# Filler matmuls on TensorE in the edge loop of the GNN kernel, between the third weight layer and the segment sums

A Trainium2 kernel in raw Bass, reviewed for correctness before it was run.

## The reference

~~~python
import numpy as np
import jax
import jax.numpy as jnp
def _softmax(x, axis=-1):
    return jax.nn.softmax(x, axis=axis)
def _gelu(x):
    return jax.nn.gelu(x, approximate=True)
def _silu(x):
    return jax.nn.silu(x)
def _sigmoid(x):
    return jax.nn.sigmoid(x)
def _layernorm(x, axis=-1, eps=1e-05):
    m = jnp.mean(x, axis=axis, keepdims=True)
    v = jnp.var(x, axis=axis, keepdims=True)
    return (x - m) / jnp.sqrt(v + eps)
def _scatter_add(tgt, idx, src, axis=0):
    return tgt.at[idx].add(src)
def _segment_sum(src, seg, n):
    return jax.ops.segment_sum(src, seg, n)
kernel_name = 'mk_gnn_preln_d1_gnn_r8_450712'
def setup_inputs(seed: int=0):
    np.random.seed(seed)
    _w = jnp.asarray
    def _rec_inputs():
        import jax
        import jax.numpy as jnp
        _gk = jax.random.key(seed)
        x = -0.000202 + 1 * jax.random.normal(jax.random.fold_in(_gk, 1), (12500, 128), jnp.float32)
        src = jax.random.randint(jax.random.fold_in(_gk, 2), (200000,), 0, 12500, jnp.int32)
        dst = jnp.minimum((12500 * jax.random.uniform(jax.random.fold_in(_gk, 3), (200000,)) ** 2.0).astype(jnp.int32), 99999)
        _o = jnp.argsort(dst, stable=True)
        src = src[_o]
        dst = dst[_o]
        edge_attr_4 = -0.0005303 + 1.00001 * jax.random.normal(jax.random.fold_in(_gk, 12), (200000, 4), jnp.float32)
        edge_weight = jax.random.uniform(jax.random.fold_in(_gk, 13), (200000,), jnp.float32, 0.0, 5.99999)
        node_vec1 = jax.random.uniform(jax.random.fold_in(_gk, 14), (12500, 1), jnp.float32, 0.0, 1)
        return (x, src, dst, edge_attr_4, edge_weight, node_vec1)
    x, src, dst, edge_attr_4, edge_weight, node_vec1 = _rec_inputs()
    def _L0_gnn_setup():
        import jax, jax.numpy as jnp
        import numpy as np
        N_NODES = 6250
        N_EDGES = 62500
        MUL = 32
        NUM_RBF = 8
        CUTOFF = 6.0
        def _forward(node_input, node_attr, edge_sh_attr, edge_scalar_distances, edge_src, edge_dst, sc_ws, sc_wv, lin1_ws, lin1_wv, fc_w1, fc_w2, fc_w3, lin2_ws, lin2_wv, alpha_w):
            N = node_input.shape[0]
            dt = node_input.dtype
            d = edge_scalar_distances[:, None]
            freqs = jnp.arange(1, NUM_RBF + 1, dtype=dt) * (jnp.pi / CUTOFF)
            fd = d * freqs
            small = jnp.abs(fd) < 1e-06
            safe_fd = jnp.where(small, jnp.ones_like(fd), fd)
            rbf = jnp.where(small, jnp.ones_like(fd), jnp.sin(safe_fd) / safe_fd)
            cut = (d <= CUTOFF).astype(dt) * (0.5 * (jnp.cos(jnp.pi * d / CUTOFF) + 1.0))
            rbf = cut * rbf
            h = jax.nn.silu(rbf @ fc_w1 / jnp.sqrt(jnp.asarray(NUM_RBF, dt)))
            h = jax.nn.silu(h @ fc_w2 / jnp.sqrt(jnp.asarray(64.0, dt)))
            weight = h @ fc_w3 / jnp.sqrt(jnp.asarray(64.0, dt))
            w00, w01, w10, w11 = jnp.split(weight, 4, axis=1)
            x_s = node_input[:, :MUL]
            x_v = node_input[:, MUL:].reshape(N, MUL, 3)
            a = node_attr
            def fctp(xs, xv, ws, wv, n_in):
                inv = 1.0 / jnp.sqrt(jnp.asarray(n_in, dt))
                s = xs @ ws * a * inv
                v = jnp.einsum('nim,io->nom', xv, wv) * a[:, :, None] * inv
                return (s, v)
            sc_s, sc_v = fctp(x_s, x_v, sc_ws, sc_wv, MUL)
            l1_s, l1_v = fctp(x_s, x_v, lin1_ws, lin1_wv, MUL)
            gs = l1_s[edge_src]
            gv = l1_v[edge_src]
            sh0 = edge_sh_attr[:, 0:1]
            sh1 = edge_sh_attr[:, 1:4]
            o00 = w00 * gs * sh0
            o01 = w01[:, :, None] * gs[:, :, None] * sh1[:, None, :]
            o10 = w10[:, :, None] * gv * sh0[:, :, None]
            o11 = w11 * (jnp.einsum('ecm,em->ec', gv, sh1) / jnp.sqrt(jnp.asarray(3.0, dt)))
            msg_s = jnp.concatenate([o00, o11], axis=1)
            msg_v = jnp.concatenate([o01, o10], axis=1)
            cnt = jax.ops.segment_sum(jnp.ones((edge_dst.shape[0],), dt), edge_dst, num_segments=N)
            cnt = jnp.clip(cnt, 1.0)[:, None]
            agg_s = jax.ops.segment_sum(msg_s, edge_dst, num_segments=N) / cnt
            agg_v = jax.ops.segment_sum(msg_v, edge_dst, num_segments=N) / cnt[:, :, None]
            inv2 = 1.0 / jnp.sqrt(jnp.asarray(2 * MUL, dt))
            l2_s = agg_s @ lin2_ws * a * inv2
            l2_v = jnp.einsum('nim,io->nom', agg_v, lin2_wv) * a[:, :, None] * inv2
            alpha = jnp.tanh(agg_s @ alpha_w * a * inv2)
            out_s = sc_s + alpha * l2_s
            out_v = sc_v + alpha[:, :, None] * l2_v
            return jnp.concatenate([out_s, out_v.reshape(N, 3 * MUL)], axis=1)
        key = jax.random.key(seed)
        ks = jax.random.split(key, 16)
        f = jnp.float32
        return {'node_input': jax.random.normal(ks[0], (N_NODES, 4 * MUL), dtype=f), 'node_attr': jnp.ones((N_NODES, 1), dtype=f), 'edge_sh_attr': jax.random.normal(ks[1], (N_EDGES, 4), dtype=f), 'edge_scalar_distances': jax.random.uniform(ks[2], (N_EDGES,), dtype=f, minval=0.1, maxval=CUTOFF), 'edge_src': jax.random.randint(ks[3], (N_EDGES,), 0, N_NODES, dtype=jnp.int32), 'edge_dst': jax.random.randint(ks[4], (N_EDGES,), 0, N_NODES, dtype=jnp.int32), 'sc_ws': jax.random.normal(ks[5], (MUL, MUL), dtype=f), 'sc_wv': jax.random.normal(ks[6], (MUL, MUL), dtype=f), 'lin1_ws': jax.random.normal(ks[7], (MUL, MUL), dtype=f), 'lin1_wv': jax.random.normal(ks[8], (MUL, MUL), dtype=f), 'fc_w1': jax.random.normal(ks[9], (NUM_RBF, 64), dtype=f), 'fc_w2': jax.random.normal(ks[10], (64, 64), dtype=f), 'fc_w3': jax.random.normal(ks[11], (64, 4 * MUL), dtype=f), 'lin2_ws': jax.random.normal(ks[12], (2 * MUL, MUL), dtype=f), 'lin2_wv': jax.random.normal(ks[13], (2 * MUL, MUL), dtype=f), 'alpha_w': jax.random.normal(ks[14], (2 * MUL, 1), dtype=f) * 0.1}
    _L0_gnn_all = _L0_gnn_setup()
    _L0_gnn_in = {k: v for k, v in _L0_gnn_all.items() if k in ('sc_ws', 'sc_wv', 'lin1_ws', 'lin1_wv', 'fc_w1', 'fc_w2', 'fc_w3', 'lin2_ws', 'lin2_wv', 'alpha_w')}
    del _L0_gnn_all
    return {'x': x, 'src': src, 'dst': dst, 'edge_attr_4': edge_attr_4, 'edge_weight': edge_weight, 'node_vec1': node_vec1, 'L0_gnn_sc_ws': _L0_gnn_in['sc_ws'], 'L0_gnn_sc_wv': _L0_gnn_in['sc_wv'], 'L0_gnn_lin1_ws': _L0_gnn_in['lin1_ws'], 'L0_gnn_lin1_wv': _L0_gnn_in['lin1_wv'], 'L0_gnn_fc_w1': _L0_gnn_in['fc_w1'], 'L0_gnn_fc_w2': _L0_gnn_in['fc_w2'], 'L0_gnn_fc_w3': _L0_gnn_in['fc_w3'], 'L0_gnn_lin2_ws': _L0_gnn_in['lin2_ws'], 'L0_gnn_lin2_wv': _L0_gnn_in['lin2_wv'], 'L0_gnn_alpha_w': _L0_gnn_in['alpha_w']}
def reference(x, src, dst, edge_attr_4, edge_weight, node_vec1, L0_gnn_sc_ws, L0_gnn_sc_wv, L0_gnn_lin1_ws, L0_gnn_lin1_wv, L0_gnn_fc_w1, L0_gnn_fc_w2, L0_gnn_fc_w3, L0_gnn_lin2_ws, L0_gnn_lin2_wv, L0_gnn_alpha_w):
    import jax
    import jax.numpy as jnp
    def _L0_gnn_ref(node_input, node_attr, edge_sh_attr, edge_scalar_distances, edge_src, edge_dst, sc_ws, sc_wv, lin1_ws, lin1_wv, fc_w1, fc_w2, fc_w3, lin2_ws, lin2_wv, alpha_w):
        import jax, jax.numpy as jnp
        import numpy as np
        N_NODES = 6250
        N_EDGES = 62500
        MUL = 32
        NUM_RBF = 8
        CUTOFF = 6.0
        def _forward(node_input, node_attr, edge_sh_attr, edge_scalar_distances, edge_src, edge_dst, sc_ws, sc_wv, lin1_ws, lin1_wv, fc_w1, fc_w2, fc_w3, lin2_ws, lin2_wv, alpha_w):
            N = node_input.shape[0]
            dt = node_input.dtype
            d = edge_scalar_distances[:, None]
            freqs = jnp.arange(1, NUM_RBF + 1, dtype=dt) * (jnp.pi / CUTOFF)
            fd = d * freqs
            small = jnp.abs(fd) < 1e-06
            safe_fd = jnp.where(small, jnp.ones_like(fd), fd)
            rbf = jnp.where(small, jnp.ones_like(fd), jnp.sin(safe_fd) / safe_fd)
            cut = (d <= CUTOFF).astype(dt) * (0.5 * (jnp.cos(jnp.pi * d / CUTOFF) + 1.0))
            rbf = cut * rbf
            h = jax.nn.silu(rbf @ fc_w1 / jnp.sqrt(jnp.asarray(NUM_RBF, dt)))
            h = jax.nn.silu(h @ fc_w2 / jnp.sqrt(jnp.asarray(64.0, dt)))
            weight = h @ fc_w3 / jnp.sqrt(jnp.asarray(64.0, dt))
            w00, w01, w10, w11 = jnp.split(weight, 4, axis=1)
            x_s = node_input[:, :MUL]
            x_v = node_input[:, MUL:].reshape(N, MUL, 3)
            a = node_attr
            def fctp(xs, xv, ws, wv, n_in):
                inv = 1.0 / jnp.sqrt(jnp.asarray(n_in, dt))
                s = xs @ ws * a * inv
                v = jnp.einsum('nim,io->nom', xv, wv) * a[:, :, None] * inv
                return (s, v)
            sc_s, sc_v = fctp(x_s, x_v, sc_ws, sc_wv, MUL)
            l1_s, l1_v = fctp(x_s, x_v, lin1_ws, lin1_wv, MUL)
            gs = l1_s[edge_src]
            gv = l1_v[edge_src]
            sh0 = edge_sh_attr[:, 0:1]
            sh1 = edge_sh_attr[:, 1:4]
            o00 = w00 * gs * sh0
            o01 = w01[:, :, None] * gs[:, :, None] * sh1[:, None, :]
            o10 = w10[:, :, None] * gv * sh0[:, :, None]
            o11 = w11 * (jnp.einsum('ecm,em->ec', gv, sh1) / jnp.sqrt(jnp.asarray(3.0, dt)))
            msg_s = jnp.concatenate([o00, o11], axis=1)
            msg_v = jnp.concatenate([o01, o10], axis=1)
            cnt = jax.ops.segment_sum(jnp.ones((edge_dst.shape[0],), dt), edge_dst, num_segments=N)
            cnt = jnp.clip(cnt, 1.0)[:, None]
            agg_s = jax.ops.segment_sum(msg_s, edge_dst, num_segments=N) / cnt
            agg_v = jax.ops.segment_sum(msg_v, edge_dst, num_segments=N) / cnt[:, :, None]
            inv2 = 1.0 / jnp.sqrt(jnp.asarray(2 * MUL, dt))
            l2_s = agg_s @ lin2_ws * a * inv2
            l2_v = jnp.einsum('nim,io->nom', agg_v, lin2_wv) * a[:, :, None] * inv2
            alpha = jnp.tanh(agg_s @ alpha_w * a * inv2)
            out_s = sc_s + alpha * l2_s
            out_v = sc_v + alpha[:, :, None] * l2_v
            return jnp.concatenate([out_s, out_v.reshape(N, 3 * MUL)], axis=1)
        return _forward(node_input, node_attr, edge_sh_attr, edge_scalar_distances, edge_src, edge_dst, sc_ws, sc_wv, lin1_ws, lin1_wv, fc_w1, fc_w2, fc_w3, lin2_ws, lin2_wv, alpha_w)
    h = jnp.maximum(_layernorm(x, axis=-1), 0.0)
    x = x + _L0_gnn_ref(h, node_vec1, edge_attr_4, edge_weight, src, dst, L0_gnn_sc_ws, L0_gnn_sc_wv, L0_gnn_lin1_ws, L0_gnn_lin1_wv, L0_gnn_fc_w1, L0_gnn_fc_w2, L0_gnn_fc_w3, L0_gnn_lin2_ws, L0_gnn_lin2_wv, L0_gnn_alpha_w)
    return x
_drawn_inputs = setup_inputs
def setup_inputs(seed=0):
    import zlib
    import numpy as np
    out = dict(_drawn_inputs(seed))
    spreads = {}
    factors = {}
    for name, (base, spread) in spreads.items():
        noise = np.random.default_rng([zlib.crc32(name.encode()), seed]).standard_normal(out[name].shape)
        drawn = base * np.exp(spread * noise) if base else spread * noise
        out[name] = jnp.asarray(drawn.astype(out[name].dtype))
    for name, factor in factors.items():
        out[name] = (out[name] * factor).astype(out[name].dtype)
    return out
~~~

## The kernel before

This version passed the check below.

Parts that the change does not touch are left out, as marked.

~~~python
from contextlib import ExitStack
from dataclasses import dataclass
import numpy as np
import concourse.bass as bass
from concourse import mybir
F32 = mybir.dt.float32
I32 = mybir.dt.int32
ALU = mybir.AluOpType
ACT = mybir.ActivationFunctionType
AX_X = mybir.AxisListType.X
P = 128
NODES, DIM = 12500, 128
EDGES = 200000
MUL, RBF, HID = 32, 8, 64
CUTOFF = 6.0
EPS = 1e-5
TILES = 6
GROUP = TILES * P
SLOTS = 4
QUAD = SLOTS * GROUP
ITERS = EDGES // QUAD
assert EDGES - ITERS * QUAD <= GROUP
SEGS = 16
SEG = QUAD // SEGS
UNIT = 2 * SEG
UNITS = QUAD // (2 * UNIT)
EDGES_PAD = (ITERS + 2) * QUAD
GROUPS = (ITERS + 1) * SLOTS
OFFSET = [u * GROUP for u in range(SLOTS)]
PAIRS = TILES // 2
META = 5 * TILES
HALVES = 2
NEAR = P // HALVES
HALF_GROUP = GROUP // HALVES
assert HALF_GROUP == UNIT == PAIRS * P
NO_NODE = 1 << 20
RING = 3
NBLK = -(-NODES // P)
NB = 4
STEPS = NBLK // NB
REST = NBLK - STEPS * NB
REST_ROWS = [min(P, NODES - (STEPS * NB + j) * P) for j in range(REST)]
MSG = 8 * MUL
assert REST == 2 and NB == 4
assert STEPS % RING == 0 and (ITERS - 2 - STEPS) % RING == 0 and NB == 2 * REST
COUNT, COLS = MSG, MSG + 1
ALPHA, L2 = 0, 1 + DIM
EARLY = 22
EARLY0 = 42
PLAIN = EARLY0 - 3 - STEPS
TAIL = NBLK - EARLY * NB
PAIR = 2
assert EARLY0 % RING == 0 and PLAIN % RING == 0 and (EARLY - 1) % RING == 0
assert EARLY0 + EARLY == ITERS - 1 and TAIL == 2 * NB + REST
LAST_ROWS = 112
assert PAIRS * LAST_ROWS >= EDGES - ITERS * QUAD and EDGES - ITERS * QUAD <= HALF_GROUP
WINDOW_STEPS = (9, 14, 19)
WIDEST_STEP = 20
SPAN = 4 * CUTOFF
TINY = 2e-5 / SPAN
FAR = 65536.0 / SPAN
ROUND = 1.5 * 2 ** 23
TURN = float(np.nextafter(np.float32(2 * np.pi), np.float32(0)))
# ... lines 64 to 79 left out
def gnn_kernel(nc, x, src, dst, sh, dist, node_vec, sc_ws, sc_wv, lin1_ws, lin1_wv,
               fc_w1, fc_w2, fc_w3, lin2_ws, lin2_wv, alpha_w, out):
    lin_table = nc.dram_tensor("lin_table", [NODES, DIM], F32, kind="Internal").ap()
    near_table = nc.dram_tensor("near_table", [GROUPS * P], F32, kind="Internal").ap()
    skip_table = nc.dram_tensor("skip_table", [NODES, DIM], F32, kind="Internal").ap()
    key_table = nc.dram_tensor("key_table", [GROUPS * GROUP], F32, kind="Internal").ap()
# ... lines 86 to 92 left out
    GB = len(group_blocks())
# ... lines 94 to 105 left out
    with ExitStack() as top:
        def sb(name, shape, dt=F32, ctx=top):
            return ctx.enter_context(nc.sbuf_tensor(name, shape, dt))
# ... lines 109 to 111 left out
        w1 = sb("w1", [P, SEGS // 2, P])
        w2 = sb("w2", [P, P])
        w3 = sb("w3", [P, 2, P])
        w_sc = sb("w_sc", [P, DIM])
        w_lin2 = sb("w_lin2", [P, 2, L2])
# ... lines 117 to 133 left out
        passes_i = sb("passes_i", [1, 1], I32)
        src_ix = sb("src_ix", [P, RING, SLOTS, TILES], I32)
        OB = 3
        lin_out = sb("lin_out", [P, OB, NB, DIM])
        lin_stored = [top.enter_context(nc.semaphore(f"lin_stored{b}")) for b in range(OB)]
        with ExitStack() as st:
            def s1(name, shape, dt=F32):
                return sb(name, shape, dt, st)
            def sem(name):
                return st.enter_context(nc.semaphore(name))
            XB, HB = 6, 3
# ... lines 145 to 182 left out
            psT = st.enter_context(nc.psum_tensor("psT", [P, 2, NB * P], F32))
            psN = st.enter_context(nc.psum_tensor("psN", [P, 2, NB, DIM], F32))
            psW = st.enter_context(nc.psum_tensor("psW", [P, 512], F32))
            psA = st.enter_context(nc.psum_tensor("psA", [P, 512], F32))
# ... lines 187 to 204 left out
            AGG = (NBLK + 1) * COLS
            PIECES = STEPS - 3
            WEIGHT_STEPS = STEPS - 5
# ... lines 208 to 212 left out
            with nc.Block() as block:
                @block.sync
                def _(sp):
# ... lines 216 to 227 left out
                    def weights():
# ... lines 229 to 231 left out
                        for half in range(2):
                            rows = slice(half * HID, (half + 1) * HID)
                            yield w2[rows, rows], fc_w2
                            yield w3[rows, half, :], fc_w3
                        yield w_sc_m[0:MUL, 0:MUL], sc_ws
                        yield w_lin2_m[0:HID, 0, 1:1 + MUL], lin2_ws
# ... lines 238 to 381 left out
                def _(dve):
# ... lines 383 to 466 left out
                    def near_turns():
                        dve.wait_ge(turns_spread, 1)
                        dve.tensor_scalar(near_end[:], psA[:, 2 * P:2 * P + 1], float(NEAR), None, ALU.mult).then_inc(place_step, 1)
                        dve.tensor_scalar(near_at[:], psA[:, 2 * P:2 * P + 1], -1.0, float(NEAR), ALU.add, ALU.mult).then_inc(place_step, 1)
                    for w in (w_lin1, w_sc_m, w1, w2, w_lin2_m, w3):
                        dve.memset(w[:], 0.0).then_inc(weights_zeroed, 1)
                    stats(0)
# ... lines 474 to 516 left out
                    dve.tensor_scalar(w1[:], w1[:], per_harmonic[:, 0:1], float(-CUTOFF / (SPAN * np.pi)), ALU.mult, ALU.mult).then_inc(const_step, 1)
                    dve.tensor_scalar(w3[:], w3[:], float(HID ** -0.5), None, ALU.mult).then_inc(const_step, 1)
        passes = nc.values_load(passes_i[0:1, 0:1], min_val=1, max_val=-(-NODES // NEAR) * NBLK + 1)
        with ExitStack() as st:
# ... lines 521 to 523 left out
            def sem(name):
                sems.append(st.enter_context(nc.semaphore(name)))
# ... lines 526 to 528 left out
            assert GB == 3
            harm = s2("harm", [P, RING, SLOTS, 4 * TILES])
            key_of = s2("key_of", [P, RING, SLOTS, TILES])
            near_at_node = s2("near_at_node", [P, RING, SLOTS])
            lin_g = s2("lin_g", [P, SLOTS * TILES, DIM])
            dist_in = s2("dist_in", [P, RING, SEG])
            far = s2("far", [P, SEG])
# ... lines 536 to 551 left out
            h2 = s2("h2", [P, 2, UNIT])
            onehot = s2("onehot", [P, SLOTS, TILES, NEAR])
            lin_sh = s2("lin_sh", [P, TILES, 3, MUL])
            dot = s2("dot", [P, 2, TILES, MUL])
            lin_sh0 = s2("lin_sh0", [P, 2, TILES, DIM])
            w_s = s2("w_s", [P, TILES, MUL])
            msg = s2("msg", [P, 2, TILES, MSG + 1])
            early_l2 = s2("early_l2", [P, NB // PAIR, PAIR, L2])
            early_pre = s2("early_pre", [P, NB])
# ... lines 561 to 566 left out
            ps_skip = st.enter_context(nc.psum_tensor("ps_skip", [P, NB * P], F32))
            ps_early = ps_skip[:, 0:PAIR * L2].rearrange("p (b c) -> p b c", c=L2)
            ps_h1 = st.enter_context(nc.psum_tensor("ps_h1", [P, 512], F32))
            ps_h2 = st.enter_context(nc.psum_tensor("ps_h2", [P, 512], F32))
            ps_w = st.enter_context(nc.psum_tensor("ps_w", [P, 8 * P], F32))
            ps_near = st.enter_context(nc.psum_tensor("ps_near", [P, 512], F32))
            ps_sums = st.enter_context(nc.psum_tensor("ps_sums", [P, 512], F32))
            ps_meta = st.enter_context(nc.psum_tensor("ps_meta", [P, 512], F32))
# ... lines 575 to 612 left out
            def w_part(u, i):
                return w_sb[:, u % 2, :].rearrange("p (t w c) -> p t w c", t=TILES, c=MUL)[:, :, i, :]
            def held(i):
                return slice(0, TILES, HALVES) if isinstance(i, int) and i == ITERS else slice(0, TILES)
            def landed(s, u):
                if isinstance(s.i, int) and s.i == ITERS:
                    return 16 * (TILES * ITERS + PAIRS)
                return 16 * (TILES * RING * s.full + TILES * (s.phase + 1))
            def wait_rows(eng, s, u):
                eng.wait_ge(gathered[u], landed(s, u))
            def slot_tiles(s, u):
                return lin_g[:, u * TILES:(u + 1) * TILES]
            def loads(s):
                return 16 * (s.full + 1)
# ... lines 627 to 630 left out
            def ps_key(u):
                return ps_slot(u)[:, 4 * TILES:]
            def harm_col(t):
                return 4 * (t % HALVES * PAIRS + t // HALVES)
            def sh_vec(u):
                in_psum = ps_slot(u)[:, 0:4 * TILES].rearrange("p (t m) -> p t m", m=4)
                return in_psum[:, :, 1:4].unsqueeze(3).to_broadcast([P, TILES, 3, MUL])
            def lin_s(s, u):
                return slot_tiles(s, u)[:, :, 0:MUL]
            def lin_v(s, u):
                return slot_tiles(s, u)[:, :, MUL:].rearrange("p t (m c) -> p t m c", m=3)
            REST_X = 16 * REST
            SKIP_STORES = 16 * (REST + STEPS)
# ... lines 644 to 647 left out
            KEY_STEPS = HALVES
            NEAR_FIRST, NEAR_PER = GB + 3, 2
            NEAR_STEPS = [NEAR_FIRST + NEAR_PER * (b + 1) for b in range(GB)]
# ... lines 651 to 658 left out
            def spread_m(ap):
                return ap.unsqueeze(2).to_broadcast([P, TILES, 3, MUL])
            assert [s.num for s in sems] == list(range(sems[0].num, sems[0].num + len(sems)))
            with nc.Fori(0, passes):
                nc.sync.sem_clear(range(sems[0].num, sems[0].num + len(sems)))
                nc.all_engine_barrier()
                with nc.Block() as block:
                    @block.sync
                    def _(sp):
# ... lines 668 to 672 left out
                        def load_key(s):
                            sp.dma_start(key_of[:, s.phase], key_table[edges(s.i)].rearrange("(u p t) -> p u t", u=SLOTS, t=TILES)).then_inc(key_in[s.phase], 16)
                        def load_near(s):
                            sp.dma_start(near_at_node[:, s.phase], near_table[bass.ds(s.i * (SLOTS * P), SLOTS * P)].rearrange("(u p) -> p u", p=P),
# ... lines 677 to 704 left out
                        def store_keys(b):
                            n = group_blocks()[b][1]
                            sp.wait_ge(near_step, NEAR_STEPS[b])
                            sp.dma_start(near_table[b * P * P:(b * P + n) * P].rearrange("(g e) -> g e", e=P), near_key[0:n, b, :]).then_inc(near_out, 16)
                            sp.wait_ge(key_step, KEY_STEPS * (b + 1))
                            sp.dma_start(key_table[b * P * GROUP:(b * P + n) * GROUP].rearrange("(g e) -> g e", e=GROUP),
                                         key_all[0:n, b % 2, :]).then_inc(key_out[b], 16)
                        store_keys(0)
                        sp.wait_ge(near_out, 16)
                        sp.wait_ge(key_out[0], 16)
                        load_key(turn_of(0))
                        load_near(turn_of(0))
                        load_dist(turn_of(1))
                        for b in range(1, GB):
                            store_keys(b)
                        sp.wait_ge(near_out, 16 * GB)
                        for b in range(1, GB):
                            sp.wait_ge(key_out[b], 16)
                        load_key(turn_of(1))
                        load_near(turn_of(1))
                        load_harm(turn_of(1))
                        load_dist(turn_of(2))
                        def body(s, share=False, early=False, store=False):
                            if share and not isinstance(s.i, int):
                                sp.wait_ge(rows_stored, REST_X + 16 * (s.i - 1))
                                load_step(s.i - 1)
                            if early:
                                load_early(s)
                            at_least(sp, msg_ready, s.i * SLOTS)
                            load_src(s.ahead(2))
                            sp.wait_ge(quot_ready, s.i + 1)
                            load_dist(s.ahead(3))
                            load_harm(s.ahead(2))
                            load_key(s.ahead(2))
                            load_near(s.ahead(2))
                            if share:
                                store_skip(s.i)
                            if store:
                                store_early(s.ahead(-1))
                        body(turn_of(0), share=True)
                        with sp.Fori(0, STEPS // RING) as t:
                            for k in range(RING):
                                body(turn_in(t, 1, k), share=True)
                        with sp.Fori(0, PLAIN // RING) as t:
                            for k in range(RING):
                                body(turn_in(t, 1 + STEPS, k))
                        for i in range(1 + STEPS + PLAIN, EARLY0):
                            body(turn_of(i))
                        body(turn_of(EARLY0), early=True)
                        with sp.Fori(0, (EARLY - 1) // RING) as t:
                            for k in range(RING):
                                body(turn_in(t, EARLY0 + 1, k), early=True, store=True)
                        store_early(turn_of(EARLY0 + EARLY - 1))
                        sp.wait_ge(gathered[0], landed(turn_of(ITERS), 0))
                        sp.wait_ge(gathered[SLOTS - 1], landed(turn_of(ITERS - 1), SLOTS - 1))
                        sp.wait_ge(src_in[0], src_loads(turn_of(RING * (ITERS // RING))))
                        load_src(turn_of(0))
                        for c in range(RING):
                            last = turn_of(ITERS - (ITERS - c) % RING)
                            sp.wait_ge(src_in[c], src_loads(last) + (0 if c else 16))
                            sp.wait_ge(key_in[c], loads(last))
                            sp.wait_ge(harm_in[c], loads(last))
                            sp.wait_ge(near_in[c], loads(last))
                            sp.wait_ge(dist_landed[c], loads(turn_of(ITERS + 1 - (ITERS + 1 - c) % RING)))
                        sp.wait_ge(x_landed, REST_X + 16 * STEPS)
                        for c in range(RING):
                            sp.wait_ge(early_in[c], 16 * len(range(c, EARLY, RING)))
                        sp.wait_ge(rows_stored, SKIP_STORES + 16 * EARLY)
                    @block.gpsimd
                    def _(pool):
                        def gather(s, u, first=False):
                            if not first:
                                if u == 0:
                                    pool.wait_ge(src_in[s.phase], src_loads(s))
                                pool.wait_ge(near_ready, s.i * SLOTS + u - SLOTS + 1)
                                pool.nop(nofuse=True)
                            rows = slice(0, LAST_ROWS if isinstance(s.i, int) and s.i == ITERS else P)
                            tiles = range(TILES)[held(s.i)]
                            for k, t in enumerate(tiles):
                                if not first and k == 2:
                                    pool.wait_ge(h2_done, s.i * SLOTS + u)
                                    pool.nop(nofuse=True)
                                if not first and k == 4:
                                    pool.wait_ge(sums_ready, s.i * SLOTS + u - SLOTS + 1)
                                    pool.nop(nofuse=True)
                                col = t % HALVES * PAIRS + t // HALVES
                                pool.indirect_dma_start(
                                    slot_tiles(s, u)[rows, t, :], None, lin_table,
                                    bass.IndirectOffsetOnAxis(ap=src_ix[rows, s.phase, u, col:col + 1], axis=0)).then_inc(gathered[u], 16)
                        for b in range(OB):
                            pool.wait_ge(lin_stored[b], 16 * (len(range(b, STEPS, OB)) + (REST if b == STEPS % OB else 0)))
                        for u in range(SLOTS):
                            gather(turn_of(0), u, first=True)
                        with pool.Fori(0, (ITERS - 2) // RING) as t:
                            for k in range(RING):
                                for u in range(SLOTS):
                                    gather(turn_in(t, 1, k), u)
                        for u in range(SLOTS):
                            gather(turn_of(ITERS - 1), u)
                        gather(turn_of(ITERS), 0)
                        for u in range(SLOTS):
                            pool.wait_ge(gathered[u], landed(turn_of(ITERS if u == 0 else ITERS - 1), u))
                        pool.dma_reset()
                    @block.tensor
                    def _(pe):
                        def layer1(i, k):
                            i, k = i + k // UNITS, k % UNITS
                            if k == 0:
                                pe.wait_ge(rbf_ready, i + 1)
                            at_least(pe, h1_ready, i * UNITS + k)
                            rows = slice(k * 4 * RBF, (k + 1) * 4 * RBF)
                            for part in range(2):
                                mm = pe.matmul(ps_h1[:, part * SEG:(part + 1) * SEG], w1[rows, 2 * k + part, :], rbf[rows, :],
                                               start=True, stop=True)
                            mm.then_inc(h1_done, 1)
                        def layer2(i, k, first=False):
                            i, k = i + k // UNITS, k % UNITS
                            if first:
                                pe.wait_ge(h1_ready, k + 1)
                            at_least(pe, h2_ready, i * UNITS + k)
                            pe.matmul(ps_h2[:, 0:UNIT], w2[:], h1[:, k % 2, :], start=True, stop=True).then_inc(h2_done, 1)
                        def layer3(i, u):
                            i, u = i + u // SLOTS, u % SLOTS
                            if isinstance(i, int) and (i == ITERS or (i == 0 and u == 0)):
                                pe.wait_ge(h2_ready, i * UNITS + u + 1)
                            at_least(pe, w_copied, i * SLOTS + u)
                            cols = h2[:, u % 2, :].rearrange("p (c j) -> p j c", j=PAIRS)
                            for j in range(PAIRS):
                                mm = pe.matmul(ps_w[:, 2 * j * P:(2 * j + 2) * P], cols[:, j, :], w3[:], start=True, stop=True)
                            mm.then_inc(w_ready, 1)
                        def near_layer(i, u):
                            n = i * SLOTS + u
                            pe.wait_ge(msg_ready, n + 1)
                            if isinstance(i, int) and i == ITERS:
                                pe.wait_ge(near_copied, n)
                            for j in range(PAIRS):
                                for half in range(1 if isinstance(i, int) and i == ITERS else HALVES):
                                    t = j * HALVES + half
                                    mm = pe.matmul(ps_near[half * NEAR:(half + 1) * NEAR, 0:MSG + 1], onehot[:, u, t, :], msg[:, u % 2, t, :],
                                                   start=(j == 0), stop=(j == PAIRS - 1))
                            mm.then_inc(near_ready, 1)
                        def segment_sum(i, u):
                            n = i * SLOTS + u
                            pe.wait_ge(near_copied, n + 1)
                            if not last_group(i):
                                pe.wait_ge(agg_ready, n + 1)
                            pe.matmul(ps_nodes(i), far_hot[:, u, :], near_sums[:, u % 2, :], start=True, stop=True).then_inc(sums_ready, 1)
                        def turn_early(n, k):
                            if isinstance(n, int) and n == 0 and k == 0:
                                pe.wait_ge(skip_ready, STEPS + 1)
                            else:
                                pe.wait_ge(early_kept, early_pairs(n, k))
                            for b in range(PAIR):
                                for c in range(2):
                                    mm = pe.transpose(ps_skip[:, (2 * b + c) * P:(2 * b + c + 1) * P], early_block(n, PAIR * k + b)[:, c * P:(c + 1) * P], ident[:])
                            mm.then_inc(early_turned, 1)
                        def apply_early(n, k):
                            pe.wait_ge(early_copied, early_pairs(n, k) + 1)
                            for b in range(PAIR):
                                for c in range(2):
                                    mm = pe.matmul(ps_early[:, b, :], sumT[:, (2 * b + c) * P:(2 * b + c + 1) * P], w_lin2[:, c, :], start=(c == 0), stop=(c == 1))
                            mm.then_inc(early_done, 1)
                        def turn_rows(i):
                            pe.wait_ge(centered, i + 1)
                            at_least(pe, skip_ready, i)
                            for b, rows in skip_rows(i):
                                mm = pe.transpose(ps_skip[:, b * P:b * P + rows], rows_in[0:rows, b, :], ident[0:rows, 0:rows])
                            mm.then_inc(rows_turned, 1)
                        def skip_layer(i):
                            pe.wait_ge(hT_ready, i + 1)
                            for b, rows in skip_rows(i):
                                mm = pe.matmul(ps_skip[0:rows, b * P:(b + 1) * P], hT_in[:, b * P:b * P + rows], w_sc[:], start=True, stop=True)
                            mm.then_inc(sc_done, 1)
                        layer1(0, 0)
                        layer1(0, 1)
                        layer2(0, 0, first=True)
                        layer1(0, 2)
                        layer2(0, 1, first=True)
                        layer3(0, 0)
                        def body(i, share=False, early=False, finish=False, last=False):
                            for u in range(SLOTS):
                                if share and u == 1:
                                    turn_rows(i)
                                if not last or u + 3 <= SLOTS:
                                    layer1(i, u + 3)
                                if not last or u + 2 <= SLOTS:
                                    layer2(i, u + 2)
                                layer3(i, u + 1)
                                if u > 0:
                                    segment_sum(i, u - 1)
                                elif not isinstance(i, int) or i > 0:
                                    segment_sum(i - 1, SLOTS - 1)
                                near_layer(i, u)
                                if share and u == 1:
                                    skip_layer(i)
                                if finish and u == 0:
                                    apply_early(i - 1 - EARLY0, 1)
                                if early and u == 1:
                                    turn_early(i - EARLY0, 0)
                                if early and u == 2:
                                    apply_early(i - EARLY0, 0)
                                if early and u == 3:
                                    turn_early(i - EARLY0, 1)
                        body(0, share=True)
                        with pe.Fori(1, STEPS + 1) as i:
                            body(i, share=True)
                        with pe.Fori(STEPS + 1, EARLY0) as i:
                            body(i)
                        for i in range(EARLY0, EARLY0 + EARLY):
                            body(i, early=True, finish=i > EARLY0)
                        body(ITERS - 1, finish=True, last=True)
                        segment_sum(ITERS - 1, SLOTS - 1)
                        near_layer(ITERS, 0)
                        segment_sum(ITERS, 0)
                    @block.scalar
                    def _(act):
                        def distances(s):
                            act.wait_ge(dist_landed[s.phase], loads(s))
                            at_least(act, quot_ready, s.i)
                            act.activation(far[:], dist_in[:, s.phase], ACT.Abs, scale=float(1 / SPAN)).then_inc(far_step, 1)
                        def sines(i):
                            act.wait_ge(frac_ready, i + 1)
                            act.activation(frac[:], frac[:], ACT.Sin, scale=TURN).then_inc(sine_ready, 1)
                            act.wait_ge(sine_ready, i + 1)
                            act.activation(frac[:, 1, :], frac[:, 1, :], ACT.Square).then_inc(square_ready, 1)
                        def silu1(i, k):
                            i, k = i + k // UNITS, k % UNITS
                            act.wait_ge(h1_done, i * UNITS + k + 1)
                            act.activation(h1[:, k % 2, :], ps_h1[:, 0:UNIT], ACT.Silu,
                                           scale=float(RBF ** -0.5)).then_inc(h1_ready, 1)
                        def silu2(i, k):
                            i, k = i + k // UNITS, k % UNITS
                            act.wait_ge(h2_done, i * UNITS + k + 1)
                            act.activation(h2[:, k % 2, :], ps_h2[:, 0:UNIT], ACT.Silu,
                                           scale=float(HID ** -0.5)).then_inc(h2_ready, 1)
                        def scale_lin(s, u):
                            s, u = s.ahead(u // SLOTS), u % SLOTS
                            n = s.i * SLOTS + u
                            wait_rows(act, s, u)
                            if u == 0:
                                act.wait_ge(harm_in[s.phase], loads(s))
                            at_least(act, w_read, n - 1)
                            for j in range(TILES)[held(s.i)]:
                                last = act.activation(lin_sh0[:, u % 2, j, :], slot_tiles(s, u)[:, j, :], ACT.Copy,
                                                      scale=harm[:, s.phase, u, harm_col(j):harm_col(j) + 1])
                            last.then_inc(lin_sh0_ready, 1)
                        def copy_w(i, u):
                            i, u = i + u // SLOTS, u % SLOTS
                            n = i * SLOTS + u
                            act.wait_ge(w_ready, n + 1)
                            at_least(act, w_read, n - 1)
                            act.activation(w_sb[:, u % 2, :], ps_w[:, 0:TILES * P], ACT.Copy).then_inc(w_copied, 1)
                        def copy_near(i, u):
                            n = i * SLOTS + u
                            act.wait_ge(near_ready, n + 1)
                            act.activation(near_sums[:, u % 2, :], ps_near[:, 0:MSG + 1], ACT.Copy).then_inc(near_copied, 1)
                        def center(i):
                            act.wait_ge(x_landed, REST_X + 16 * i)
                            for b, rows in skip_rows(i):
                                last = act.activation(rows_in[0:rows, b, :], x_in[0:rows, b, :], ACT.Relu, bias=minus_mean[0:rows, bass.ds(skip_block(i, b), 1)])
                            last.then_inc(centered, 1)
                        def copy_rows(i):
                            act.wait_ge(rows_turned, i + 1)
                            blk, rows = skip_rows(i)[-1]
                            act.activation(hT_in[:, 0:blk * P + rows], ps_skip[:, 0:blk * P + rows], ACT.Copy).then_inc(hT_ready, 1)
                        def scale_sc(i):
                            act.wait_ge(sc_done, i + 1)
                            for b, rows in skip_rows(i):
                                last = act.activation(ps_skip[0:rows, b * P:(b + 1) * P], ps_skip[0:rows, b * P:(b + 1) * P], ACT.Copy,
                                                      scale=row_scale[0:rows, bass.ds(skip_block(i, b), 1)])
                            last.then_inc(sc_scaled, 1)
                        def copy_early(n, k):
                            act.wait_ge(early_turned, early_pairs(n, k) + 1)
                            act.activation(sumT[:], ps_skip[:], ACT.Copy).then_inc(early_copied, 1)
                        def keep_early(n, k):
                            act.wait_ge(early_done, early_pairs(n, k) + 1)
                            if not isinstance(n, int) or n > 0:
                                act.wait_ge(early_ready, early_pairs(n, k) - 1)
                            act.activation(early_l2[:, k], ps_early, ACT.Copy).then_inc(early_kept, 1)
                        def early_tanh(n, k):
                            cols = slice(PAIR * k, PAIR * (k + 1))
                            act.wait_ge(early_pre_ready, early_pairs(n, k) + 1)
                            act.activation(early_alpha[:, cols], early_pre[:, cols], ACT.Tanh).then_inc(early_alpha_ready, 1)
                        distances(turn_of(0))
                        sines(0)
                        silu1(0, 0)
                        silu1(0, 1)
                        silu2(0, 0)
                        silu1(0, 2)
                        silu2(0, 1)
                        distances(turn_of(1))
                        for b in range(GB):
                            act.wait_ge(key_out[b], 16)
                        copy_w(0, 0)
                        for u in range(2):
                            scale_lin(turn_of(0), u)
                        def body(s, share=False, early=False, finish=False, last=False):
                            i = s.i
                            n = i - EARLY0
                            for u in range(SLOTS):
                                if u == 0:
                                    sines(i + 1)
                                if u == 1 and not last:
                                    distances(s.ahead(2))
                                if share and u == 1:
                                    copy_rows(i)
                                if share and u == 2:
                                    scale_sc(i)
                                if finish and u == 0:
                                    copy_early(n - 1, 1)
                                if finish and u == 1:
                                    keep_early(n - 1, 1)
                                if early and u == 2:
                                    copy_early(n, 0)
                                if early and u == 3:
                                    keep_early(n, 0)
                                if not last or u + 3 <= SLOTS:
                                    silu1(i, u + 3)
                                if not last or u + 2 <= SLOTS:
# ... lines 1024 to 1051 left out
                    def _(dve):
# ... lines 1053 to 1129 left out
                        def products(s, u):
                            s, u = s.ahead(u // SLOTS), u % SLOTS
                            i = s.i
                            if u == 0:
                                dve.wait_ge(harm_in[s.phase], loads(s))
                                dve.wait_ge(key_in[s.phase], loads(s))
                                dve.wait_ge(near_in[s.phase], loads(s))
                            dve.tensor_copy(ps_slot(u)[:, 0:4 * TILES].rearrange("p (j h m) -> p j h m", j=PAIRS, h=HALVES),
                                            harm[:, s.phase, u].rearrange("p (h j m) -> p j h m", h=HALVES, j=PAIRS)).then_inc(harm_ready, 1)
                            dve.tensor_copy(ps_key(u), key_of[:, s.phase, u]).then_inc(meta_ready, 1)
# ... lines 1140 to 1143 left out
                        def columns(s, u):
# ... lines 1145 to 1154 left out
                            dve.wait_ge(meta_ready, n + 1)
                            dve.tensor_tensor(onehot[:, u, h], iota1[:, 0:NEAR].unsqueeze(1).to_broadcast([P, TILES, NEAR])[:, h],
                                              ps_key(u).unsqueeze(2).to_broadcast([P, TILES, NEAR])[:, h], ALU.is_equal)
                            dve.wait_ge(lin_sh_ready, n + 1)
                            dve.tensor_reduce(dot[:, u % 2, h], lin_sh[:, h].rearrange("p t m c -> p t c m"), AX_X, ALU.add).then_inc(dot_ready, 1)
# ... lines 1160 to 1281 left out
        with ExitStack() as st:
            def s3(name, shape, dt=F32):
                return sb(name, shape, dt, st)
            def sem(name):
                return st.enter_context(nc.semaphore(name))
# ... lines 1287 to 1296 left out
            ps_pair = st.enter_context(nc.psum_tensor("ps_pair", [P, PAIRS_3, 512], F32))
# ... lines 1298 to 1377 left out
def kernel(x, src, dst, edge_attr_4, edge_weight, node_vec1, L0_gnn_sc_ws, L0_gnn_sc_wv, L0_gnn_lin1_ws, L0_gnn_lin1_wv,
# ... lines 1379 to 1393 left out
    for name, a in inputs.items():
        arrays[f"in_{name}"] = np.ascontiguousarray(a)
        args.append(nc.dram_tensor(f"in_{name}", arrays[f"in_{name}"].shape, mybir.dt.from_np(arrays[f"in_{name}"].dtype),
                                   kind="ExternalInput").ap())
    args.append(nc.dram_tensor("out_dram", (NODES, DIM), F32, kind="ExternalOutput").ap())
# ... lines 1399 to 1401 left out
~~~

## The change

The change gives TensorE extra work in every slot of the main edge loop, so that its activity does not lapse while it waits on other engines and its clock stays at the full rate. A helper `keep_busy(n)` issues `n` matmuls of the constant weights `w2` and `w3` into the quarter of `ps_w` that no layer uses. It is called with 2 after `layer3`, ahead of the waits in `segment_sum` and `near_layer`. The results are never read, so no semaphore is added.

~~~diff
--- before.py
+++ after.py
@@ -831,8 +831,11 @@
                             cols = h2[:, u % 2, :].rearrange("p (c j) -> p j c", j=PAIRS)
                             for j in range(PAIRS):
                                 mm = pe.matmul(ps_w[:, 2 * j * P:(2 * j + 2) * P], cols[:, j, :], w3[:], start=True, stop=True)
                             mm.then_inc(w_ready, 1)
+                        def keep_busy(n):
+                            for _ in range(n):
+                                pe.matmul(ps_w[:, TILES * P:], w2[:], w3[:], start=True, stop=True)
                         def near_layer(i, u):
                             n = i * SLOTS + u
                             pe.wait_ge(msg_ready, n + 1)
                             if isinstance(i, int) and i == ITERS:
@@ -889,8 +892,9 @@
                                     layer1(i, u + 3)
                                 if not last or u + 2 <= SLOTS:
                                     layer2(i, u + 2)
                                 layer3(i, u + 1)
+                                keep_busy(2)
                                 if u > 0:
                                     segment_sum(i, u - 1)
                                 elif not isinstance(i, int) or i > 0:
                                     segment_sum(i - 1, SLOTS - 1)
~~~

## The check

The check is the build for the chip, then a run in the instruction-level simulator with its race detector on. The run must end, and the outputs must be finite and agree with the reference within bounds. The ways it can end:

A. it passes
B. a data race: two accesses to the same memory (SBUF, PSUM or DRAM) that nothing orders, a PSUM bank conflict among them
C. a semaphore race: a wait that different increments can meet, or an increment or clear that is not ordered with a wait and can change what the wait sees
D. deadlock or hang: instructions wait on each other for ever, whether the build finds the cycle, the simulator stops, or the run times out
E. NaN or inf turns up in an output or on the way
F. wrong values: finite, but they differ from the reference by more than the check allows
G. a read of memory that was never written or still holds another tile's data, or an access out of bounds
H. the build refuses the kernel: no space, an operand or instruction that the hardware rules do not allow, or a check of the builder such as low-precision accumulation
I. the chip stops the program with an error

## The review, before the run

**Geometry of the new write.** `ps_w` is `[P, 8 * P]` fp32, which is 1024 columns or two 2 KiB banks. Columns 0..511 are the first bank and 512..1023 the second. `keep_busy` writes `ps_w[:, TILES * P:]`, columns 768..1023, on all 128 partitions. `layer3` writes `2*j*P:(2*j+2)*P` for j = 0, 1, 2, so its j = 2 result lies in columns 512..767. The filler therefore shares the second bank, in all four quadrants, with live data.

**Who reads that bank.** ScalarE does, in `copy_w`: `act.activation(w_sb[:, u % 2, :], ps_w[:, 0:TILES * P], ACT.Copy)`. Its columns 512..767 are in the filler's bank.

**What orders the two.** Take n as the group of `layer3(i, u + 1)`.
- PE waits `at_least(pe, w_copied, n)`, so the copy of group n-1 is finished before layer 3 and the filler after it.
- The last matmul of `layer3` does `mm.then_inc(w_ready, 1)`.
- ScalarE's `act.wait_ge(w_ready, n + 1)` can pass at that moment.
- PE then issues two filler matmuls with no wait and no increment. The next PE wait on `w_copied` is in the following `layer3`.

Between `w_ready` = n+1 and `w_copied` = n+1, PE writes the bank while ScalarE may read it. Program order puts the filler after the increment, so the increment cannot cover it. Nothing orders the pair. There are 65 bodies of 4 slots, so this happens 260 times a pass, with 520 filler matmuls.

The overlap is also likely in time. ScalarE has `silu1` and `silu2` to do while PE runs `layer3`, after which it can be waiting for `w_ready`. The filler starts on PE at just that point.

**Do disjoint columns excuse it?** By bytes there is no overlap: 768..1023 against 0..767. The Trainium skill's page "PSUM — Partial Sum Buffer" says otherwise for banks. A TensorE write and a ScalarE read of one bank and quadrant at once collide even at disjoint columns, raise an error and can corrupt the read. The old code keeps to that rule in the parts shown. `layer1`, `layer2`, `layer3`, `turn_rows` and `apply_early` each wait for the reader of their bank before writing it again. The filler is the first visible PE write into a bank handed to a reader.

**Accumulate bits.** `start=True` clears the bits of the whole second bank but not its data. The j = 2 result stays intact, and every `layer3` matmul is itself `start=True, stop=True`. The sums are safe.

**PE against PE.** Two fillers write the same columns, then a later `layer3` writes the same bank. Matmuls complete in program order, so this is safe.

**Operands.** `w2` and `w3` were zeroed and loaded in the first stage, and nothing shown rewrites them in the loop. There is no unwritten read. `w2[:]` is 128 by 128, and `w3[:]` is 2×128 moving columns giving 256 outputs, which matches the destination and stays inside one bank. `layer3` already uses `w3[:]` this way, so the build should accept it.

**Semaphores and hangs.** The filler has no wait and no increment, so every count on `w_ready`, `w_copied`, `near_ready` and `sums_ready` is unchanged. It only delays `segment_sum` and `near_layer`. No cycle can arise. After the last filler PE still runs `segment_sum` and `near_layer` with increments, so the end of the block is covered.

**Space.** `ps_skip`, `ps_h1`, `ps_h2`, `ps_near`, `ps_sums` and `ps_meta` take one bank each and `ps_w` takes two, which fills all 8. No tensor is added.

**Values.** Nothing visible reads columns 768..1023, and the old layers never wrote them. If the check looked only at bytes, the result would be unchanged.

The least trusted place is `pe.matmul(ps_w[:, TILES * P:], w2[:], w3[:], ...)` running beside `copy_w`. The remaining doubt is whether the detector works by bank or by byte.

A 0.22, B 0.72, C 0.01, D 0.01, E 0.005, F 0.01, G 0.005, H 0.01, I 0.01.

Forecast: B

## The result

The version failed with a data race.

~~~text
PsumBankConflict: PSUM bank conflict (core 0): Activation READ(ps_w) and the earlier PE WRITE(ps_w) both use PSUM bank 4, partitions 0-31, and nothing orders them: the earlier instruction is PE instruction #222 and engine Activation is only synchronized with PE instructions through #220. Two engines may not access one 2048-byte PSUM bank within the same 32-partition quadrant at the same time, reads included and whether or not their bytes overlap (here partitions 0-127 on PE and 0-127 on Activation): the bank is one single-ported RAM per partition and the hardware does not arbitrate. On trn2 the NEFF runs to completion and NRT reports TRAINIUM_NC_ERROR_TYPE_PSUM_COLLISION (NRT_EXEC_COMPLETED_WITH_ERR, code 1004), a colliding read can return corrupted data and a colliding Activation or DVE write is mostly dropped; measured for every pairing of a PE write, an Activation read or write and a DVE read or write in one block, clean across quadrants and across banks. Order the two with a semaphore wait, or put them on different banks. (neuron-cc's scheduler fences such pairs, in a pass concourse does not run; Tile serializes the accesses to each PSUM bank.)
Prior Instruction I-2401 :  PE Matmult out=[dt.float32@ps_w_set+768:[[1024, 128], [1, 256]]] in=[dt.float32@w3_set:[[256, 128], [1, 256]], dt.float32@w2_set:[[128, 128], [1, 128]]] start_tensor_calc=True stop_tensor_calc=True tile_size=(128, 128) tile_position=(0, 0) 
Current Instruction I-5174 : ACT Activation wait:S[w_ready]>=2 out=[dt.float32@key_all_set+768:[[1536, 128], [1, 768]]] in=[dt.float32@ps_w_set:[[1024, 128], [1, 768]], 0, 1, 0] func=ActivationFunctionType.Copy  update:S[w_copied]++1
~~~

## The repair

A later version passed the same check. Against the failing version:

~~~diff
--- before.py
+++ after.py
@@ -29,18 +29,19 @@
 OFFSET = [u * GROUP for u in range(SLOTS)]
 PAIRS = TILES // 2
 META = 5 * TILES
 HALVES = 2
 NEAR = P // HALVES
 HALF_GROUP = GROUP // HALVES
 assert HALF_GROUP == UNIT == PAIRS * P
 NO_NODE = 1 << 20
 RING = 3
+WARM = 2
 NBLK = -(-NODES // P)
 NB = 4
 STEPS = NBLK // NB
 REST = NBLK - STEPS * NB
 REST_ROWS = [min(P, NODES - (STEPS * NB + j) * P) for j in range(REST)]
 MSG = 8 * MUL
 assert REST == 2 and NB == 4
 assert STEPS % RING == 0 and (ITERS - 2 - STEPS) % RING == 0 and NB == 2 * REST
 COUNT, COLS = MSG, MSG + 1
@@ -822,25 +823,24 @@
                             if first:
                                 pe.wait_ge(h1_ready, k + 1)
                             at_least(pe, h2_ready, i * UNITS + k)
                             pe.matmul(ps_h2[:, 0:UNIT], w2[:], h1[:, k % 2, :], start=True, stop=True).then_inc(h2_done, 1)
                         def layer3(i, u):
                             i, u = i + u // SLOTS, u % SLOTS
                             if isinstance(i, int) and (i == ITERS or (i == 0 and u == 0)):
                                 pe.wait_ge(h2_ready, i * UNITS + u + 1)
                             at_least(pe, w_copied, i * SLOTS + u)
+                            for _ in range(WARM):
+                                pe.matmul(ps_w[:, TILES * P:], w2[:], w3[:], start=True, stop=True)
                             cols = h2[:, u % 2, :].rearrange("p (c j) -> p j c", j=PAIRS)
                             for j in range(PAIRS):
                                 mm = pe.matmul(ps_w[:, 2 * j * P:(2 * j + 2) * P], cols[:, j, :], w3[:], start=True, stop=True)
                             mm.then_inc(w_ready, 1)
-                        def keep_busy(n):
-                            for _ in range(n):
-                                pe.matmul(ps_w[:, TILES * P:], w2[:], w3[:], start=True, stop=True)
                         def near_layer(i, u):
                             n = i * SLOTS + u
                             pe.wait_ge(msg_ready, n + 1)
                             if isinstance(i, int) and i == ITERS:
                                 pe.wait_ge(near_copied, n)
                             for j in range(PAIRS):
                                 for half in range(1 if isinstance(i, int) and i == ITERS else HALVES):
                                     t = j * HALVES + half
                                     mm = pe.matmul(ps_near[half * NEAR:(half + 1) * NEAR, 0:MSG + 1], onehot[:, u, t, :], msg[:, u % 2, t, :],
@@ -887,19 +887,18 @@
                         def body(i, share=False, early=False, finish=False, last=False):
                             for u in range(SLOTS):
                                 if share and u == 1:
                                     turn_rows(i)
                                 if not last or u + 3 <= SLOTS:
                                     layer1(i, u + 3)
                                 if not last or u + 2 <= SLOTS:
                                     layer2(i, u + 2)
                                 layer3(i, u + 1)
-                                keep_busy(2)
                                 if u > 0:
                                     segment_sum(i, u - 1)
                                 elif not isinstance(i, int) or i > 0:
                                     segment_sum(i - 1, SLOTS - 1)
                                 near_layer(i, u)
                                 if share and u == 1:
                                     skip_layer(i)
                                 if finish and u == 0:
                                     apply_early(i - 1 - EARLY0, 1)
~~~

## Which parts matter

Each of these was run through the same check:

- only the part of the repair at lines 38 to 38 (from `NBLK = -(-NODES // P)`) of the failing version: failed with a data race, as before
- only the part of the repair at lines 896 to 896 (from `keep_busy(2)`) of the failing version: passed the check

## Why

**The fault.** The call `keep_busy(2)` stands directly after `layer3(i, u + 1)`. The helper issues `pe.matmul(ps_w[:, TILES * P:], w2[:], w3[:], start=True, stop=True)` with no wait and no increment. With `TILES` = 6 and `P` = 128 it writes columns 768..1023 of `ps_w`. A bank holds 512 fp32 columns, so these lie in the tensor's second bank, together with columns 512..767, where the j = 2 matmul of `layer3` puts live results. `copy_w` reads `ps_w[:, 0:TILES * P]`, which is columns 0..767 and so touches that bank too.

**How the message comes about.** The read carries `wait:S[w_ready]>=2`. In `copy_w` the wait is `act.wait_ge(w_ready, n + 1)`, so n = 1, which is i = 0 and u = 1. The output is printed as `key_all_set+768`. The definition of `w_sb` is left out, but the offset fits `w_sb[:, u % 2, :]` with u = 1 if the two share memory.

On PE, the call before the bodies, `layer3(0, 0)`, brings `w_ready` to 1. In `body(0)` at u = 0, `layer3(i, u + 1)` is `layer3(0, 1)`. Its last matmul brings `w_ready` to 2, and the two filler matmuls follow.

ScalarE is thus ordered after that last `layer3` matmul and after nothing later. The numbers agree: synchronised "only" through #220, with the conflicting write at #222. This fits #220 as the j = 2 matmul and #221 and #222 as the fillers, though that numbering is inferred. The write's output `ps_w_set+768:[[1024, 128], [1, 256]]` and its inputs `w3_set` and `w2_set` identify it as a filler.

No edge runs the other way. PE next waits on `w_copied` in the following `layer3`, after the filler has been issued. The same pattern stands in every slot of the 65 bodies; the tool stopped at the first one it found.

**The repair.** It moves the two matmuls into `layer3`, after `at_least(pe, w_copied, i * SLOTS + u)` and before the three live matmuls. Both sides are then ordered by semaphores that already existed. The wait on `w_copied` puts the filler after the copy of the previous group. The increment of `w_ready` on the last live matmul comes after the filler in PE's program order, so the next `copy_w` is ordered behind it. The bank is shared as before, but only while PE owns it. This cures the race and does not merely quiet the check.

**Which lines matter.**
- Removing `keep_busy(2)` alone passed. That call is the whole fault; that version simply has no filler.
- `WARM = 2` alone failed as before. It is only a constant.
- Deleting the definition of `keep_busy` can have no effect once nothing calls it.
- The two matmuls placed in `layer3` do not remove the race. They keep the filler work in a safe place, and the full repair shows that this place is clean. Adding them while leaving the old call in place was not run; the old call would still be unordered.

**Not settled.** No run shows whether the filler raises the PE clock or shortens the kernel, in the old place or the new one. The new place is also a different moment: the fillers now run ahead of the live matmuls of `layer3` instead of after them and just ahead of `segment_sum` and `near_layer`. On the inferred numbering the tool names the second filler and not the first; why is not shown.

## On a chip

It can do harm on a chip whenever the two accesses overlap in time. The Trainium skill's page "PSUM — Partial Sum Buffer" reports that a TensorE write and a ScalarE read in one bank and quadrant raise `PSUM_COLLISION` even at disjoint columns and can hand the reader wrong data, which here would be the edge weights copied into `w_sb`. How often they would overlap in this kernel is not shown.

## The review in hindsight

The review forecast B and named the right pair of accesses. The deciding step was "Program order puts the filler after the increment, so the increment cannot cover it", joined with the column arithmetic that puts 512..767 and 768..1023 in one bank. The tool's "only synchronized with PE instructions through #220" is that argument in numbers, and its `w_ready` value of 2 is the review's n + 1 for the first `keep_busy` call in `body(0)`.

Its claim that disjoint columns do not help was also right: the message says "whether or not their bytes overlap". The 0.22 left on a pass came from doubt whether the detector works by bank or by byte, and the run settles that for banks. The points it closed as safe (operands, semaphore counts, values of the unread columns) are not contradicted: the repaired version issues the same matmul on the same columns and passes.

## What to carry to other kernels

When an instruction is added whose result nobody reads, still find the PSUM bank it writes and every access to that bank by another engine; unused columns beside live ones are not free space, because the hazard goes by bank and quadrant. Check on which side of the handover it stands: a write issued after the increment that releases the bank is not covered by that increment. In this kernel the passing repair puts the write between the wait for the last reader and the matmul that carries the increment for the next one. Elsewhere, check also that no accumulation group is open in the bank at that point, since `start=True` clears the bits of the whole bank in the quadrants it writes.
